# A change to a kernel

A Trainium2 kernel in raw Bass. Each change is traced through the code before it is run; then its result is given, and at the end why.

## The inputs

The reference program's inputs, by name, type and shape:

~~~text
x: float32 [625, 1024]
src: int32 [20625]
dst: int32 [20625]
edge_type_8: int32 [20625]
L0_gnn_weight: float32 [8, 1024, 1024]
L0_gnn_root: float32 [1024, 1024]
L0_gnn_bias: float32 [1024]
L0_gnn_w_gate: float32 [2048, 1024]
L0_gnn_b_gate: float32 [1024]
L0_ffn_weight_int8: int8 [1024, 1024]
L0_ffn_weight_scale: float32 [1024, 1]
L0_ffn_bias: float32 [1024]
L1_gnn_W: float32 [1024, 1024]
L1_gnn_b: float32 [1024]
L1_ffn_router_w: float32 [1024, 8]
L1_ffn_w1: float32 [8, 1024, 256]
L1_ffn_b1: float32 [8, 256]
L1_ffn_w2: float32 [8, 256, 1024]
L1_ffn_b2: float32 [8, 1024]
L1_ffn_sw1: float32 [1024, 256]
L1_ffn_sb1: float32 [256]
L1_ffn_sw2: float32 [256, 1024]
L1_ffn_sb2: float32 [1024]
~~~

## The kernel

This version passes the check below. Parts that the changes do not touch are left out, as marked.

~~~python
from contextlib import ExitStack
import numpy as np
import concourse.bass as bass
from concourse import mybir
F32 = mybir.dt.float32
F32R = mybir.dt.float32r
BF16 = mybir.dt.bfloat16
I32 = mybir.dt.int32
I8 = mybir.dt.int8
ALU = mybir.AluOpType
ACT = mybir.ActivationFunctionType
AX = mybir.AxisListType.X
N, D, R, E = 625, 1024, 8, 20625
P, C = 125, 5
NPAD = 626
# ... lines 16 to 22 left out
ACCN = 128 * 25008
EARLIER = 1024.0
# ... lines 25 to 34 stand in the diff
NB = 8
WINDOWS = (0, 4)
HALF = (slice(0, 512), slice(512, D))
# ... lines 38 to 40 left out
    def up(self, *events):
        self.n += self.step
        for ev in events:
            self.value_of[ev] = (self.sem, self.n)
        return self.sem, self.step
# ... lines 46 to 48 left out
    def wait_ge(self, sem, value):
        if self.had.get(id(sem), 0) < value:
            self.had[id(sem)] = value
            self.e.wait_ge(sem, value)
# ... lines 53 to 61 left out
class Banks:
# ... lines 63 to 65 left out
        self.turn, self.held, self.freed, self.of = 0, {}, [()] * NB, {}
    def take(self, name, *freed):
        while self.turn % NB in self.held.values():
            self.turn += 1
        b = self.turn % NB
        self.turn += 1
        self.held[name] = self.of[name] = b
        old = self.freed[b]
        self.freed[b] = freed or old
        return b, old
    def drop(self, *names):
        for name in names:
            del self.held[name]
def gnn_ffn_kernel(nc, x, src, dst, typ, w_root, w_rel, w_gate, w_gnn, w_e1, w_e2, w_s1, w_s2, w_int8,
                   rbias, gbias, wscale, fbias, nbias, router, b1, b2, out):
    hd = nc.dram_tensor("h_scratch", (R, 2, 128, C * 1024), F32, kind="Internal").ap()
    xed = nc.dram_tensor("xe_scratch", (NSP, D), F32, kind="Internal").ap()
# ... lines 83 to 88 left out
    with ExitStack() as ctx:
        def sb(name, shape, dt, where=ctx):
            return where.enter_context(nc.sbuf_tensor(name, shape, dt))
        phx = ExitStack()
        ZX = sb("ZX", [P, C, D], F32, phx)
        XLw = sb("XL", [128, C, D], F32, phx)
        phx.close()
# ... lines 96 to 102 stand in the diff
        xTh = sb("xTh", [128, 8, NPAD], F32R)
        xTl = sb("xTl", [128, 8, NPAD], F32R)
        sb("holex", [128, 2 * C * D - 16 * NPAD], F32)
        Uw = sb("U", [128, C, D], F32)
# ... lines 107 to 109 left out
        EOs = sb("EOs", [HC, 3, D], F32, phx)
# ... lines 111 to 114 left out
        BAw = sb("BA", [128, D], F32)
        BBw = sb("BB", [128, D], F32)
        U, XL, BA, BB = Uw[0:P], XLw[0:P], BAw[0:P], BBw[0:P]
        ident = sb("ident", [128, 128], F32)
        identb = sb("identb", [128, 128], BF16)
        onesf = sb("onesf", [128, 128], F32)
# ... lines 121 to 130 left out
        triu = sb("triu", [128, 128], F32)
        wt8 = sb("wt8", [P, 8], F32)
        dms = sb("dms", [P, 2 * C], F32)
        dms7 = sb("dms7", [P, 1], F32)
# ... lines 135 to 139 left out
        ps = ctx.enter_context(nc.psum_tensor("ps", [128, NB, 512], F32))
# ... lines 141 to 160 left out
        Z = sb("Z", [128, ACCN // 2048], F32, ph0)
# ... lines 162 to 172 left out
        X = sb("X", [P, C, D], F32, ph3)
# ... lines 174 to 184 left out
        gh = sb("gh", [P, C, D], F32R, ph5)
        gl = sb("gl", [P, C, D], F32R, ph5)
        ph5.close()
        ph6 = ExitStack()
        S7 = sb("S7", [HC, 2, N], F32R, ph6)
        ph6.close()
# ... lines 191 to 211 stand in the diff
        value_of, counts, known = {}, [], []
        def count(name, step=1):
            counts.append(Count(ctx.enter_context(nc.semaphore(name)), value_of, step))
            return counts[-1]
        def at(*event):
            return value_of[event] if known else value_of.get(event, (None, 0))
        product = count("products_done")
        a_hi, v_lo, p_lo = count("act_high_parts"), count("dve_low_parts"), count("pool_low_parts")
        a_row, v_row, p_row = count("act_done"), count("dve_done"), count("pool_done")
        a_out, v_out = count("act_evicted"), count("dve_evicted")
# ... lines 222 to 227 left out
        d_zero, d_slot = count("adj_zeroed", 16), count("slots_zeroed", 16)
        d_kr = [count(f"key_rows{i}", 16) for i in range(4)]
        d_acc = count("adj_added", 16)
        d_he = [count(f"h_out{i}", 16) for i in range(NHE)]
        d_adj = [count(f"adj_in{i}", 16) for i in range(2)]
        d_h = [count(f"h_in{i}", 16) for i in range(RT)]
# ... lines 234 to 239 stand in the diff
        d_g = [count(f"expert_back{i}", 16) for i in range(2 * C)]
        d_out = count("out_stored", 16)
        banks = Banks()
# ... lines 243 to 252 left out
        for hf in range(2):
# ... lines 254 to 260 left out
        for hf in range(2):
# ... lines 262 to 268 left out
        for n in range(8):
            if n < 6:
                group(w_e1[n + 1], 128, *[("e1", n + 1, t) for t in range(4)])
            group(w_e2[n], 128, *[("e2", n, t // 2, t % 2) for t in range(4)])
            if n == 6:
# ... lines 274 to 280 stand in the diff
        def high_parts(e, on, to, split):
            for i in range(split[0], min(to, len(tiles))):
# ... lines 283 to 288 left out
                e.copy(h, s).then_inc(*a_hi.up(("hi", i)))
# ... lines 290 to 295 left out
                    e.tensor_tensor(l, s, h.bitcast(F32), ALU.subtract).then_inc(*own.up(("lo", i)))
            split[0] = max(split[0], min(to, len(tiles)))
        adj_zeros = [accd.rearrange("(p a b) o -> p a (b o)", p=128, a=16)[:, a, :] for a in range(16)]
        zeros = []
# ... lines 300 to 309 left out
        adjacency = lambda r: accd[0:DUMMY, :].rearrange("(c p f) o -> p c (f o)", c=C, p=128)[:, :, r * N:(r + 1) * N]
        acr = [a[:].rearrange("p (c i) -> p c i", c=C) for a in acb]
        keep = [sm[:, 7, :], sm[:, 4, :]]
        whole, rest = whole_[:, 0:C, 0:N], rest_[:, 0:C, 0:N]
# ... lines 314 to 320 stand in the diff
            for r0, r1 in ((0, 128),) if c < C - 1 else ((0, 112), (112, P)):
                e.dma_start(to[r0:r1, c, :], x[c * P + r0:c * P + r1, :]).then_inc(*landed.up(*([event] if r1 >= P else [])))
        h_last = [("h_out", R - 1, hf, c) for hf in range(2) for c in range(C)]
        def sync(e, on):
            def load(g):
                source, rows, n = groups[g]
                name = next(k for k, i in tile.items() if tiles[i][0] == g)
                if g >= 2:
                    for i in range(len(tiles)):
                        if tiles[i][0] == g - 2:
                            on.wait_ge(*at("hi", i))
                            on.wait_ge(*at("lo", i))
                if name[0] == "gate" and g <= tiles[tile["gate", 0, 4]][0]:
                    on.wait_ge(*at("zx copied", 1))
                if g in (tiles[tile["e1", 2, 0]][0], tiles[tile["e2", 0, 0, 0]][0]):
                    on.wait_ge(*at("slots_in", 0, 1))
                e.dma_start(stage[0:rows, g % 2, 0:n * 512], source).then_inc(*d_group[g % 2].up(("loaded", g)))
            first = lambda *name: tiles[tile[name]][0]
            for i, a in enumerate((src, dst, typ)):
                e.dma_start(er[i][:], a.rearrange("(p t) -> p t", p=TK)).then_inc(*d_edge.up(("edges",)))
            x_rows(e, Uw, 0, d_x[0], ("x", 0))
            load(0)
            x_rows(e, Uw, 2, d_x[2], ("x", 2))
            x_rows(e, Uw, 4, d_x[4], ("x", 4))
# ... lines 345 to 350 stand in the diff
                if r >= 2:
                    on.wait_ge(*at("adj", r - 2))
                    on.wait_ge(*at("total", max(r - 2, 1)))
                e.dma_start(acr[r % 2], adjacency(r)).then_inc(*d_adj[r % 2].up(("acb", r)))
            def h_in(r, hf):
                for k in range(C):
# ... lines 357 to 359 left out
                    e.dma_start(ring[:, i % RT, :, :].bitcast(F32).rearrange("p a n -> p (a n)"), h_part(r, hf, k)).then_inc(*d_h[i % RT].up(("lo", i)))
            for g in range(2, first("gate", 0, 0)):
                load(g)
                if 12 <= g < 12 + len(zeros):
                    on.wait_ge(*at("Z"))
                    e.dma_start(*zeros[g - 12]).then_inc(*d_slot.up(("slot zero",)))
# ... lines 366 to 389 left out
            e.dma_start(BAw[:], wscale.partition_broadcast(128)).then_inc(*d_ba.up(("wscale",)))
            e.dma_start(BBw[:], fbias.partition_broadcast(128)).then_inc(*d_bb.up(("fbias",)))
            load(first("gnn", 1, 0))
            load(first("gnn", 1, 4))
            on.wait_ge(*at("ffn scaled", C - 1, 1))
            e.dma_start(BAw[:], nbias.partition_broadcast(128)).then_inc(*d_ba.up(("nbias",)))
# ... lines 396 to 402 stand in the diff
                for j in range(2):
                    s, (_, row) = (2 * n + j) % 3, xe_row(n, j)
                    for hf in range(2):
                        on.wait_ge(*at("eo", n, j, hf))
                    e.dma_start(eod[row:row + HC, :], EOs[:, s, :]).then_inc(*d_eo[s].up(("eo out", n, j)))
                for g in range(first("s1", 0) + 9 + 2 * n, first("s1", 0) + 11 + 2 * n):
                    if g < len(groups):
                        load(g)
            for c in range(C):
                for hf in range(2):
                    on.wait_ge(*at("y own", c, hf))
                    for rows in (slice(0, 112), slice(112, P)):
                        e.dma_start(out_v[rows, c, HALF[hf]], X[rows, c, HALF[hf]]).then_inc(*d_out.up(("out",)))
            on.wait_ge(*at("out"))
        def tensor(e, on):
# ... lines 418 to 478 left out
            for unit in range(R + 2):
                for hf in range(2):
                    freed = lambda c, unit=unit, hf=hf: ("u" if unit == 0 else "he", unit, c, hf) if unit else ("u", 0, c, hf)
                    first = unit_tile(unit, hf, 0)
# ... lines 483 to 508 left out
            for r in range(R):
                def also(k):
                    if k == 2:
                        counts(r)
                    if r == R - 1:
                        most_turned(k)
# ... lines 515 to 556 left out
            for c in range(C):
# ... lines 558 to 572 left out
                pair = [banks.take(("adj turn", c, v), ("at", c)) for v in range(2)]
# ... lines 574 to 585 left out
            by_chunk(("gnn", 1), tile["gnn", 1, 0], 8, x_stat, lambda c: ("g", c, 1), lambda c: (), nothing, nothing)
# ... lines 587 to 592 left out
            for c in range(C):
                for hf in range(2):
# ... lines 595 to 603 left out
                    ins.then_inc(*product.up(("sum", c, hf), ("gnn end",)))
# ... lines 605 to 607 left out
            def logits(v):
                v0, vn = HV[v]
                b, freed = banks.take(("logits", v), ("logits", v, "out"))
                on.wait_ge(*at("n4", "lo", (2, 4)[v], 1))
                on.wait_ge(*at("router low"))
                for ev in freed:
                    on.wait_ge(*at(*ev))
                for k in range(8):
                    for n, (s, m) in enumerate(((rwh, xTh), (rwl, xTh), (rwh, xTl))):
# ... lines 617 to 623 stand in the diff
                    for (f, v), (b, old) in took.items():
                        v0, vn = HV[v] if n == 8 else (0, CAP)
                        on.wait_ge(*at("lo", i0 + t4))
                        for ev in (*ready, *old):
                            on.wait_ge(*at(*ev))
                        for kk in range(2):
                            k = 2 * t4 + kk
                            ws = slice(kk * 256 + f * 128, kk * 256 + (f + 1) * 128)
                            for j, (a, m) in enumerate(((mh, th), (mh, tl), (ml, th))):
# ... lines 633 to 638 stand in the diff
                    q, _ = xe_row(n, j)
                    for k4 in range(2):
                        b, freed = banks.take(("slots", n, j, k4), ("xel", n, j, k4))
# ... lines 642 to 647 left out
                        ins.then_inc(*product.up(("slots turned", n, j, k4)))
# ... lines 649 to 651 left out
            def routed_out(n):
                freed = (lambda j, hf: ("own low", j, hf)) if n == 7 else (lambda j, hf: ("eo", n, j, hf))
                took = {(j, hf): banks.take(("out", n, j, hf), freed(j, hf)) for hf in range(2) for j in range(2)}
                for hf in range(2):
                    for k in range(2):
                        i = tile["e2", n, hf, k]
                        mh, ml = rh[:, i % RT, :], rl[:, i % RT, :]
                        for j in range(2):
                            b, old = took[j, hf]
                            on.wait_ge(*at("lo", i))
                            on.wait_ge(*at("hl", n, 1, 0))
                            for ev in old:
                                on.wait_ge(*at(*ev))
                            h, l = (v[:, n % 2, k, j * HC:(j + 1) * HC] for v in (hh, hl))
                            for q, (a, m) in enumerate(((h, mh), (h, ml), (l, mh))):
                                ins = e.matmul(ps[0:HC, b, :], a, m, start=k == 0 and q == 0, stop=k == 1 and q == 2)
                            ins.then_inc(*product.up(("out", n, j, hf, k), *([("used", i)] if j == 1 else [])))
                banks.drop(*[("out", n, j, hf) for j, hf in took])
            def second_biases(hf, chunks):
# ... lines 671 to 677 stand in the diff
                    banks.drop(("b2", c, hf))
            logits(0)
            turn("n4", C - 2, U, ("n4", "norm", C - 2))
            turn("n4", C - 1, U, ("n4", "norm", C - 1))
            logits(1)
            b, freed = banks.take(("logits turn",), ("logits copied",))
# ... lines 684 to 686 left out
                on.wait_ge(*at(*ev))
            for c in range(C):
# ... lines 689 to 714 stand in the diff
            second_biases(0, range(C))
            expert_turn(0)
            expert_turn(1)
            routed_in(0)
            for n in range(6):
                routed_in(n + 1)
                expert_turn(n + 2)
                if n == 4:
# ... lines 723 to 727 left out
                    for j in range(2):
                        for c in range(C):
                            o = ps[0:HC, trio[j][0], c * P:(c + 1) * P] if c < 4 else ps[0:HC, trio[2][0], j * P:(j + 1) * P]
                            ins = e.transpose(o, BB[:, c * CAP + j * HC:c * CAP + (j + 1) * HC], ident[0:P, 0:P])
# ... lines 732 to 742 stand in the diff
                for j in range(2):
                    on.wait_ge(*at("own low", j, hf))
                for ev in freed:
                    on.wait_ge(*at(*ev))
                for j in range(2):
                    i = own_tile(j, hf)
# ... lines 749 to 763 stand in the diff
            for r in range(R):
# ... lines 765 to 768 left out
                for o, n0, nn in ((b, 0, 314), (b_, 314, N - 314)):
# ... lines 770 to 807 left out
        def scalar(e, on):
            split = [0]
# ... lines 810 to 994 left out
            def routed_out(n):
                for t in range(4):
                    highs(tile["e2", n, t // 2, t % 2] + RT)
                if n == 7:
                    for hf in range(2):
                        for j in range(2):
                            i = own_tile(j, hf)
                            on.wait_ge(*at("out", 7, j, hf, 1))
                            on.wait_ge(*at("used", i - RT))
                            e.copy(rh[0:HC, i % RT, :], ps[0:HC, banks.of["out", 7, j, hf], :]).then_inc(*a_out.up(("own high", j, hf)))
                    return
                for j in range(2):
                    m = 2 * n + j
# ... lines 1008 to 1013 stand in the diff
            logits(0)
# ... lines 1015 to 1028 stand in the diff
            for n in range(6):
                routed_in(n + 1)
                slots(n + 2)
                if n == 4:
# ... lines 1033 to 1035 left out
                    for j in range(2):
                        e.copy(S7[:, j, 0:4 * P], ps[0:HC, banks.of["s7", j], 0:4 * P]).then_inc(*a_out.up(("S7", j)))
                    e.copy(S7[:, :, 4 * P:N], ps[0:HC, banks.of["s7", 2], 0:2 * P].rearrange("p (j n) -> p j n", j=2)).then_inc(*a_out.up(("S7", 2)))
                routed_out(n)
# ... lines 1040 to 1050 stand in the diff
            def stats(name, c, hf, source, *ready):
                for ev in ready:
                    on.wait_ge(*at(*ev))
                e.bn_stats(st[:, c, hf, :], source[:, c, HALF[hf]]).then_inc(*v_row.up((name, "stat", c, hf)))
# ... lines 1055 to 1333 left out
                e.tensor_tensor(U[:, c, HALF[hf]], ps[0:P, banks.of["gnn", hf, c], :], BA[:, HALF[hf]], ALU.add).then_inc(*v_out.up(("g", c, hf)))
# ... lines 1335 to 1347 left out
            for c in range(C):
                for hf in range(2):
                    on.wait_ge(*at("sum", c, hf))
                    on.wait_ge(*at("inverse root"))
                    e.scalar_tensor_tensor(out=X[:, c, HALF[hf]], in0=ps[0:P, banks.of["sum", c, hf], :], scalar=deg[:, 3, c:c + 1], in1=X[:, c, HALF[hf]],
                                           op0=ALU.mult, op1=ALU.add).then_inc(*v_out.up(("x3", c, hf)))
                    stats("n4", c, hf, X, ("x3", c, hf))
                    if hf == 1 and c > 1:
# ... lines 1356 to 1364 stand in the diff
            col = lambda i: gs[:, i, :].unsqueeze(2).broadcast_to([P, C, 8])
            wtb = wt8[:].unsqueeze(1).broadcast_to([P, C, 8])
            on.wait_ge(*at("logits copied"))
            e.tensor_reduce(gs[:, 0, :], ga[0][:], AX, ALU.max).then_inc(*v_row.up(("top",)))
            on.wait_ge(*at("top"))
            e.tensor_tensor(ga[1][:], ga[0][:], col(0), ALU.subtract).then_inc(*v_row.up(("centred",)))
            on.wait_ge(*at("exp"))
            e.tensor_reduce(gs[:, 1, :], ga[2][:], AX, ALU.add).then_inc(*v_row.up(("exp sum",)))
            on.wait_ge(*at("exp sum"))
            e.reciprocal(gs[:, 2, :], gs[:, 1, :]).then_inc(*v_row.up(("exp inverse",)))
# ... lines 1375 to 1390 left out
            e.tensor_tensor(ga[5][:], ga[3][:], MK[:, 0, :, :], ALU.mult).then_inc(*v_row.up(("gate 1",)))
            on.wait_ge(*at("gate 1"))
            e.tensor_tensor(ga[5][:], ga[3][:], ga[5][:], ALU.subtract).then_inc(*v_row.up(("gates left",)))
            first_max(1, ga[5][:], MK[:, 1, :, :], ("gates left",), ("masks",))
            def middle(n, v, hs, *over):
                v0, vn = HV[v] if n == 8 else (0, CAP)
                for f in range(2):
                    o, h, l = (t[:, f, v0:v0 + vn] for t in hs)
                    on.wait_ge(*at("hm", n, f, v))
                    for ev in over:
                        on.wait_ge(*at(*ev))
                    e.tensor_copy(h, o).then_inc(*v_row.up(("hh", n, f, v)))
# ... lines 1403 to 1409 stand in the diff
            e.tensor_copy(tot[:].rearrange("p a c n -> p (a c n)"), ps[0:P, b, 80:160]).then_inc(*v_out.up(("ranks copied",)))
            e.memset(off[:, :, 0, :], 0.0).then_inc(*v_row.up(("off", 0)))
            on.wait_ge(*at("ranks copied"))
# ... lines 1413 to 1418 left out
            e.scalar_tensor_tensor(out=ga[6][:], in0=pos[:, 0, :, :], scalar=float(CAP), in1=MK[:, 0, :, :], op0=ALU.is_lt, op1=ALU.mult).then_inc(
                *v_row.up(("kept 1",)))
            e.tensor_scalar(tot[:, 0, 0, :], off[:, 0, C, :], float(CAP), None, ALU.min).then_inc(*v_row.up(("taken",)))
# ... lines 1422 to 1424 left out
            e.scalar_tensor_tensor(out=ga[7][:], in0=pos[:, 1, :, :], scalar=float(CAP), in1=MK[:, 1, :, :], op0=ALU.is_lt, op1=ALU.mult).then_inc(
                *v_row.up(("kept 2",)))
            on.wait_ge(*at("kept 2"))
            on.wait_ge(*at("ws8"))
            e.tensor_tensor(sv[:].rearrange("p k c n -> p (k c) n"), pos[:].rearrange("p k c n -> p (k c) n"), ws8[:], ALU.add).then_inc(*v_row.up(("sv",)))
            on.wait_ge(*at("sv"))
            e.tensor_tensor(sv[:, 0], sv[:, 0], ga[6][:], ALU.mult).then_inc(*v_row.up())
            e.tensor_tensor(sv[:, 1], sv[:, 1], ga[7][:], ALU.mult).then_inc(*v_row.up(("sv kept",)))
            on.wait_ge(*at("sv kept"))
# ... lines 1434 to 1446 stand in the diff
            middle(8, 1, (hsm, hsh, hsl))
            e.tensor_tensor(ga[0][:], ga[3][:], ga[6][:], ALU.mult).then_inc(*v_row.up())
            e.tensor_tensor(ga[1][:], ga[3][:], ga[7][:], ALU.mult).then_inc(*v_row.up(("g kept",)))
            on.wait_ge(*at("g kept"))
            e.tensor_reduce(gs[:, 5, :], ga[0][:], AX, ALU.add).then_inc(*v_row.up())
            e.tensor_reduce(gs[:, 6, :], ga[1][:], AX, ALU.add).then_inc(*v_row.up(("g12",)))
            on.wait_ge(*at("g12"))
            e.tensor_tensor(gs[:, 7, :], gs[:, 5, :], gs[:, 6, :], ALU.add).then_inc(*v_row.up(("denominator",)))
            on.wait_ge(*at("denominator"))
            e.tensor_scalar(gs[:, 7, :], gs[:, 7, :], float(np.finfo(np.float32).eps), None, ALU.max).then_inc(*v_row.up(("denominator 2",)))
            on.wait_ge(*at("denominator 2"))
            e.reciprocal(gs[:, 8, :], gs[:, 7, :]).then_inc(*v_row.up(("denominator 3",)))
            on.wait_ge(*at("denominator 3"))
            e.tensor_tensor(gs[:, 5, :], gs[:, 5, :], gs[:, 8, :], ALU.mult).then_inc(*v_row.up())
            e.tensor_tensor(gs[:, 6, :], gs[:, 6, :], gs[:, 8, :], ALU.mult).then_inc(*v_row.up(("g12 scaled",)))
            on.wait_ge(*at("g12 scaled"))
# ... lines 1463 to 1470 stand in the diff
                for cc in range(C):
                    on.wait_ge(*at("x plus fbias", cc))
                e.tensor_scalar(BB[:, c * CAP:(c + 1) * CAP], BA[:, 0:CAP], p7[:, c:c + 1], None, ALU.is_equal).then_inc(*v_row.up(("T7",)))
            for hf in range(2):
                for c in range(C):
                    on.wait_ge(*at("shared", hf, c))
                    on.wait_ge(*at("x3", c, hf))
                    on.wait_ge(*at("n4", "norm", c))
                    e.scalar_tensor_tensor(out=X[:, c, HALF[hf]], in0=ps[0:P, banks.of["shared", hf, c], :], scalar=0.1, in1=X[:, c, HALF[hf]],
                                           op0=ALU.mult, op1=ALU.add).then_inc(*v_out.up(("y shared", c, hf)))
            def second_biases(hf, chunks):
                for c in chunks:
                    on.wait_ge(*at("b2", c, hf))
                    on.wait_ge(*at("y shared", c, hf))
                    e.tensor_tensor(X[:, c, HALF[hf]], X[:, c, HALF[hf]], ps[0:P, banks.of["b2", c, hf], :], ALU.add).then_inc(*v_out.up(("y b2", c, hf)))
            def slots(n):
                for j in range(2):
                    for k4 in range(2):
                        ks, cols = slice(4 * k4, 4 * k4 + 4), slice(j * HC, (j + 1) * HC)
                        on.wait_ge(*at("xeh", n, j, k4))
                        e.tensor_tensor(xel[:, n % 2, ks, cols], ps[:, banks.of["slots", n, j, k4], 0:4 * HC].rearrange("p (k n) -> p k n", k=4),
                                        xeh[:, n % 2, ks, cols].bitcast(F32), ALU.subtract).then_inc(*v_out.up(("xel", n, j, k4)))
# ... lines 1493 to 1496 left out
            def routed_out(n):
                for t in range(4):
                    lows(tile["e2", n, t // 2, t % 2] + RT)
            def combine(c, k):
                on.wait_ge(*at("back", 2 * c + k))
                on.wait_ge(*at("comb"))
                for hf in range(2):
# ... lines 1504 to 1510 stand in the diff
            slots(1)
            routed_in(0)
            for n in range(6):
# ... lines 1514 to 1540 stand in the diff
                on.wait_ge(*at(*ev))
            for r in range(R):
# ... lines 1543 to 1549 left out
                e.tensor_scalar(crow[:, 314:N], ps[0:1, banks.of["many", 6], 0:N - 314], 1.0, None, ALU.max).then_inc(*f_dve.up(("f crow", r)))
# ... lines 1551 to 1583 left out
        def pool(e, on):
            split = [0]
            lows = lambda to: low_parts(e, on, to, split, p_lo)
            loose = dict(allow_small_or_imprecise_dtypes=True)
            e.memset(onesf[:], 1.0).then_inc(*p_row.up(("ones",)))
            on.wait_ge(*at("ones"))
            e.affine_select(out=ident[:], in_=onesf[:], pattern=[[-1, 128]], compare_op=ALU.is_equal, fill=0.0, base=0,
                            channel_multiplier=1).then_inc(*p_row.up(("ident",)))
            e.memset(Z[:], 0.0).then_inc(*p_row.up(("Z",)))
            e.memset(later[:], 1.0).then_inc(*p_row.up(("later ones",)))
            on.wait_ge(*at("later ones"))
            e.affine_select(out=later[:], in_=later[:], pattern=[[1, (2 * TG - 1) * 128]], compare_op=ALU.is_ge, fill=EARLIER, base=(1 - TG) * 128,
                            channel_multiplier=-1).then_inc(*p_row.up(("later",)))
            e.iota(dum[:], pattern=[[128, TG]], base=DUMMY, channel_multiplier=1, **loose).then_inc(*p_row.up(("dum",)))
            e.affine_select(out=triu[:], in_=onesf[:], pattern=[[1, 128]], compare_op=ALU.is_gt, fill=0.0, base=0,
# ... lines 1599 to 1605 stand in the diff
                on.wait_ge(*at("Z"))
                e.dma_start(place, Z[:]).then_inc(*d_zero.up(("adj zero",)))
# ... lines 1608 to 1615 left out
            for c in range(C):
                on.wait_ge(*at("total", R - 1))
                e.tensor_tensor(part_of(Atot, c, c), part_of(Atot, c, c), ident[0:P, 0:P], ALU.add).then_inc(*p_row.up(("self loops",)))
# ... lines 1619 to 1632 left out
            for c in range(C):
                on.wait_ge(*at("n2", "norm", c))
                on.wait_ge(*at("fbias"))
                e.tensor_tensor(X[:, c, :], X[:, c, :], BB[:], ALU.add).then_inc(*p_row.up(("x plus fbias", c)))
            on.wait_ge(*at("w8"))
            on.wait_ge(*at("gate", 1, C - 1))
            e.tensor_copy(Wb[:, 0, :], W8a[:, 0, :].bitcast(I8)).then_inc(*p_row.up(("wb", 0)))
            split[0] = G0 + 2
            for c in range(C):
                if c < C - 1:
                    for hf in range(2):
                        on.wait_ge(*at("ffn scaled", c, hf))
                        on.wait_ge(*at("x plus fbias", c))
                        e.tensor_tensor(X[:, c, HALF[hf]], X[:, c, HALF[hf]], U[:, c, HALF[hf]], ALU.add).then_inc(*p_row.up(("x2", c, hf)))
                lows(G0 + 2 + 2 * min(c + 1, 4))
# ... lines 1648 to 1658 stand in the diff
                for k in range(2):
# ... lines 1660 to 1666 stand in the diff
                    on.wait_ge(*at("filled"))
                    if n >= 2:
                        on.wait_ge(*at("slots turned", n - 2, j, 1))
                    e.dma_start(U[0:HC, q, :], xed[row:row + HC, :]).then_inc(*d_xe[q].up(("slots_in", n, j)))
            for n in range(8):
                slots_in(n)
            for i, g in enumerate(gathered):
                c, k = divmod(i, 2)
                for n, j in ((5, 1), (6, 0), (6, 1)):
                    on.wait_ge(*at("eo out", n, j))
# ... lines 1677 to 1686 stand in the diff
            for r in range(R):
                if r:
# ... lines 1689 to 1691 left out
                for hf in range(2):
                    for way in (5, 6):
                        for k in range(C):
# ... lines 1695 to 1699 left out
                            e.dma_start(Hf[:], h[:, 0:512]).then_inc(*d_fh.up(("f h high", r, hf, way, k)))
# ... lines 1701 to 1742 left out
def _layout(i):
    i = {k: np.asarray(v) for k, v in i.items()}
# ... lines 1745 to 1747 left out
    def up(w):
        return w.reshape(-1, 8, 128, 256).transpose(0, 2, 1, 3).reshape(-1, 128, 2048)
# ... lines 1750 to 1756 stand in the diff
        "w_rel": np.concatenate([square(w) for w in i["L0_gnn_weight"]]),
        "w_gate": square(i["L0_gnn_w_gate"]),
# ... lines 1759 to 1761 left out
        "w_int8": i["L0_ffn_weight_int8"].T.reshape(8, 128, D).transpose(1, 0, 2).reshape(128, 8 * D),
# ... lines 1763 to 1778 left out
~~~

## The check

Each version is built for the chip and then run in the instruction-level simulator with its race detector on. The run must end, and the outputs must be finite and agree with the reference within bounds. A version can fail by a data race, a semaphore race, a deadlock, NaN or inf, wrong values, a read of memory that it has not written, or a refusal by the build. The simulator fills memory that was never written with NaN and refuses most reads of bytes that still belong to an earlier tile.

## Change 1, to the kernel above

~~~diff
--- before.py
+++ after.py
@@ -25,10 +25,11 @@
 CAP = 196
 HC = CAP // 2
 NS = 8 * CAP
-NSP = NS + 2 * N
+NSP = NS + 2 * C * 128
 NS7 = 7 * CAP
 EPS = 1e-5
 MAGIC = 12582912.0
+K2 = 73
 RT = 10
 SW = 2048
 NHE = 6
@@ -96,7 +97,7 @@
         xeh = sb("xeh", [128, 2, 8, CAP], F32R, phx)
         xel = sb("xel", [128, 2, 8, CAP], F32R, phx)
         phx.close()
-        G = sb("G", [P, 2 * C, D], F32, phx)
+        G = sb("G", [128, 2 * C, D], F32, phx)
         phx.close()
         whole_, rest_ = (sb(n, [P, 8, NPAD], F32, phx) for n in ("whole", "rest"))
         phx.close()
@@ -191,21 +192,22 @@
         ph6 = ExitStack()
         hsm, hsh, hsl = (sb(n, [128, 2, NPAD], t, ph6) for n, t in (("hsm", F32), ("hsh", F32R), ("hsl", F32R)))
         hm, hh, hl = (sb(n, [128, 2, 2, CAP], t, ph6) for n, t in (("hm", F32), ("hh", F32R), ("hl", F32R)))
-        SI = sb("SI", [P, 2, C], I32, ph6)
-        SI7 = sb("SI7", [P, 2, C], I32, ph6)
+        SI = sb("SI", [128, 2, C], I32, ph6)
+        SI7 = sb("SI7", [128, 2, C], I32, ph6)
         ws8 = sb("ws8", [P, 2 * C, 8], F32, ph6)
         p7 = sb("p7", [P, 2 * C], F32, ph6)
         sv = sb("sv", [P, 2, C, 8], F32, ph6)
         sif = sb("sif", [P, 2 * C], F32, ph6)
-        b2s = sb("b2s", [9, D], F32, ph6)
-        cT = sb("cT", [9, N], F32, ph6)
+        b2s = sb("b2s", [K2, D], F32R, ph6)
+        cT = sb("cT", [K2, N], F32R, ph6)
         ga = [sb(f"ga{i}", [P, C, 8], F32, ph6) for i in range(8)]
         gs = sb("gs", [P, 10, C], F32, ph6)
         MK = sb("MK", [P, 2, C, 8], F32, ph6)
         tot = sb("tot", [P, 2, C, 8], F32, ph6)
         off = sb("off", [P, 2, C + 1, 8], F32, ph6)
         pos = sb("pos", [P, 2, C, 8], F32, ph6)
-        comb = sb("comb", [P, C, 9], F32, ph6)
+        comb = sb("comb", [P, C, K2], F32, ph6)
+        combh = sb("combh", [P, C, 9], F32R, ph6)
         ph6.close()
         lgT = BA[0:8, 0:N]
         cn = st[:].rearrange("p c a b -> p (c a b)")[:, 0:R * C].rearrange("p (r c) -> p r c", r=R)
@@ -234,6 +236,7 @@
         d_xl = count("x_again", 16)
         d_fa, d_fh, d_gr = (count(f"{n}", 16) for n in ("many_adj", "many_h", "rest_in"))
         d_sm, d_b2, d_w8 = count("router_in", 16), count("b2_in", 16), count("int8_in", 16)
+        d_lane = count("lanes_padded", 16)
         d_sc = count("slots_filled", 16)
         d_xe = [count(f"slots_in{i}", 16) for i in range(4)]
         d_eo = [count(f"expert_out{i}", 16) for i in range(3)]
@@ -274,7 +277,7 @@
                 group(w_e1[7], 128, *[("e1", 7, t) for t in range(4)])
         unit_tile = lambda unit, hf, k: tile[("root", hf, k) if unit == 0 else ("rel", unit - 1, hf, k) if unit <= R else ("zx", hf, k)]
         G0, S1 = tile["gnn", 0, 0], tile["s1", 0]
-        pool_lo = [*range(G0 + 2, G0 + 10), *range(S1 + 2, S1 + 8)]
+        pool_lo = [*range(G0 + 2, G0 + 10)]
         def places(i):
             g, t, rows = tiles[i]
             return stage[0:rows, g % 2, t * 512:(t + 1) * 512], rh[0:rows, i % RT, :], rl[0:rows, i % RT, :]
@@ -314,7 +317,8 @@
         part_of = lambda t, i, j: t[:, i, j * P:(j + 1) * P]
         pairs = [(i, j) for i in range(C) for j in range(i)]
         swaps = lambda c: [(i, j) for a, b in pairs[2 * c:2 * c + 2] for i, j in ((a, b), (b, a))] + [(c, c)]
-        gathered = [U[:, i, :] for i in range(C)] + [G[:, i, :] for i in range(7, 10)] + [BA[:], BB[:]]
+        gathered = [Uw[:, i, :] for i in range(C)] + [G[:, i, :] for i in range(7, 10)] + [BAw[:], BBw[:]]
+        own_order = [(0, 0), (1, 0), (0, 1), (1, 1), (2, 0), (2, 1), (3, 0), (3, 1), (4, 0), (4, 1)]
         xe_row = lambda n, j: (2 * (n % 2) + j, n * CAP + j * HC)
         own_tile = lambda j, hf: len(tiles) + 2 * j + hf
         def x_rows(e, to, c, landed, event):
@@ -345,6 +349,8 @@
             load(1)
             e.dma_start(BAw[:], rbias.partition_broadcast(128)).then_inc(*d_ba.up(("rbias",)))
             e.dma_start(BBw[:], gbias.partition_broadcast(128)).then_inc(*d_bb.up(("gbias",)))
+            on.wait_ge(*at("Z"))
+            e.dma_start(Uw[P:128, C - 1, :], Z[0:128 - P, 0:D]).then_inc(*d_lane.up(("lanes of none",)))
             def adjacency_in(r):
                 on.wait_ge(*at("added", TILES - 1))
                 on.wait_ge(*at("slot zero"))
@@ -396,7 +402,7 @@
             for g in range(first("s1", 0), first("s1", 0) + 4):
                 load(g)
             on.wait_ge(*at("gnn end"))
-            e.dma_start(b2s[:], b2).then_inc(*d_b2.up(("b2",)))
+            e.dma_start(EOs[0:K2, 0, :], b2).then_inc(*d_b2.up(("b2",)))
             for g in range(first("s1", 0) + 4, first("s1", 0) + 9):
                 load(g)
             for n in range(7):
@@ -617,7 +623,7 @@
                         ins = e.matmul(ps[0:8, b, 0:vn], s[:, k, :], m[:, k, v0:v0 + vn], start=k == 0 and n == 0, stop=k == 7 and n == 2)
                 ins.then_inc(*product.up(("logits", v)))
                 banks.drop(("logits", v))
-            def expert_in(n, halves, i0, th, tl, ready, freed, closes):
+            def expert_in(n, halves, i0, th, tl, ready, freed, closes, also=None):
                 took = {(f, v): banks.take(("in", n, f, v), freed(f, v)) for f in range(2) for v in halves}
                 for t4 in range(4):
                     mh, ml = rh[:, (i0 + t4) % RT, :], rl[:, (i0 + t4) % RT, :]
@@ -633,6 +639,8 @@
                                 ins = e.matmul(ps[:, b, 0:vn], a[:, ws], m[:, k, v0:v0 + vn], start=k == 0 and j == 0, stop=k == 7 and j == 2)
                         done = [("used", i0 + t4)] if closes and f == 1 else []
                         ins.then_inc(*product.up(("in", n, f, v, t4), *done))
+                    if also:
+                        also(t4)
                 banks.drop(*[("in", n, f, v) for f, v in took])
             def expert_turn(n):
                 for j in range(2):
@@ -671,7 +679,8 @@
                 for c in chunks:
                     b, freed = banks.take(("b2", c, hf), ("y b2", c, hf))
                     on.wait_ge(*at("cT"))
-                    on.wait_ge(*at("b2"))
+                    on.wait_ge(*at("b2 high"))
+                    on.wait_ge(*at("b2 low"))
                     for ev in freed:
                         on.wait_ge(*at(*ev))
                     e.matmul(ps[0:P, b, :], cT[:, c * P:(c + 1) * P], b2s[:, HALF[hf]], start=True, stop=True).then_inc(*product.up(("b2", c, hf)))
@@ -689,26 +698,29 @@
                 ins = e.transpose(ps[0:P, b, 8 * c:8 * c + 8], lgT[:, c * P:(c + 1) * P], ident[0:8, 0:8])
             ins.then_inc(*product.up(("logits turned",)))
             banks.drop(("logits turn",))
-            b, freed = banks.take(("rank",), ("ranks copied",))
-            shared = lambda v, closes: expert_in(8, (v,), S1, xTh, xTl, (("n4", "lo", C - 1, 1), ("pad again",)), lambda f, v: ("hm", 8, f, v), closes)
+            def ranks(t4):
+                if t4 == 2:
+                    b, freed = banks.take(("rank",), ("ranks copied",))
+                    m = MK[:].rearrange("p a c n -> p (a c n)")
+                    on.wait_ge(*at("masks"))
+                    on.wait_ge(*at("triu"))
+                    for ev in freed:
+                        on.wait_ge(*at(*ev))
+                    e.matmul(ps[0:P, b, 0:80], triu[0:P, 0:P], m, start=True, stop=True)
+                    e.matmul(ps[0:P, b, 80:160], onesf[0:P, 0:P], m, start=True, stop=True).then_inc(*product.up(("ranks",)))
+                    banks.drop(("rank",))
+            shared = lambda v, closes: expert_in(8, (v,), S1, xTh, xTl, (("n4", "lo", C - 1, 1), ("pad again",)), lambda f, v: ("hm", 8, f, v), closes,
+                                                 None if v else ranks)
             shared(0, False)
-            m = MK[:].rearrange("p a c n -> p (a c n)")
-            on.wait_ge(*at("masks"))
-            on.wait_ge(*at("triu"))
-            for ev in freed:
-                on.wait_ge(*at(*ev))
-            e.matmul(ps[0:P, b, 0:80], triu[0:P, 0:P], m, start=True, stop=True)
-            e.matmul(ps[0:P, b, 80:160], onesf[0:P, 0:P], m, start=True, stop=True).then_inc(*product.up(("ranks",)))
-            banks.drop(("rank",))
             shared(1, True)
             for hf in range(2):
                 by_tile(("shared", hf), tile["s2", hf, 0], 2, hs_stat, lambda c: ("y shared", c, hf), (("hl", 8, 1, 0), ("hl", 8, 1, 1)))
             pair = [banks.take(("comb", v), ("cT half", v)) for v in range(2)]
-            on.wait_ge(*at("comb"))
+            on.wait_ge(*at("comb low"))
             for ev in (*pair[0][1], *pair[1][1]):
                 on.wait_ge(*at(*ev))
             for c in range(C):
-                o = ps[0:9, pair[0][0], c * P:(c + 1) * P] if c < 4 else ps[0:9, pair[1][0], 0:P]
+                o = ps[0:K2, pair[0][0], c * P:(c + 1) * P] if c < 4 else ps[0:K2, pair[1][0], 0:P]
                 ins = e.transpose(o, comb[:, c, :], ident[0:P, 0:P])
             ins.then_inc(*product.up(("comb turned",)))
             banks.drop(("comb", 0), ("comb", 1))
@@ -732,11 +744,11 @@
                     ins.then_inc(*product.up(("T7 turned",)))
                     banks.drop(*[("s7", v) for v in range(3)])
                 routed_out(n)
+                if n < C:
+                    second_biases(1, (n,))
             routed_out(6)
             routed_in(7)
-            second_biases(1, range(3))
             routed_out(7)
-            second_biases(1, range(3, C))
             def own(c, hf):
                 b, freed = banks.take(("own", c, hf), ("y own", c, hf))
                 on.wait_ge(*at("S7", 2))
@@ -749,15 +761,9 @@
                     for v in (rh, rl):
                         ins = e.matmul(ps[0:P, b, :], S7[:, j, c * P:(c + 1) * P], v[0:HC, i % RT, :], start=j == 0 and v is rh, stop=j == 1 and v is rl)
                 ins.then_inc(*product.up(("own", c, hf)))
-            own(0, 0)
-            own(1, 0)
-            own(0, 1)
-            for c in range(C):
-                if c:
-                    own(c, 1)
-                    if c + 1 < C:
-                        own(c + 1, 0)
-                banks.drop(("own", c, 0), ("own", c, 1))
+            for c, hf in own_order:
+                own(c, hf)
+                banks.drop(("own", c, hf))
         def many_products(e, on, freed):
             for ev in [*many_starts, *freed]:
                 on.wait_ge(*at(*ev))
@@ -1008,6 +1014,7 @@
                     for hf in range(2):
                         on.wait_ge(*at("out", n, j, hf, 1))
                         on.wait_ge(*at("gnn end"))
+                        on.wait_ge(*at("b2 low"))
                         if m >= 3:
                             on.wait_ge(*at("eo out", (m - 3) // 2, (m - 3) % 2))
                         e.copy(EOs[:, m % 3, HALF[hf]], ps[0:HC, banks.of["out", n, j, hf], :]).then_inc(*a_out.up(("eo", n, j, hf)))
@@ -1015,14 +1022,16 @@
             turned("n4", C - 2, xTh)
             turned("n4", C - 1, xTh)
             logits(1)
+            on.wait_ge(*at("b2"))
+            e.copy(b2s[:], EOs[0:K2, 0, :]).then_inc(*a_row.up(("b2 high",)))
             on.wait_ge(*at("centred"))
             e.activation(ga[2][:], ga[1][:], ACT.Exp).then_inc(*a_row.up(("exp",)))
             highs(S1 + RT)
             silu(8, 0, hsm, ("gnn end",))
             silu(8, 1, hsm, ("gnn end",))
             on.wait_ge(*at("comb turned"))
-            e.copy(cT[:, 0:4 * P], ps[0:9, banks.of["comb", 0], 0:4 * P]).then_inc(*a_out.up(("cT half", 0)))
-            e.copy(cT[:, 4 * P:N], ps[0:9, banks.of["comb", 1], 0:P]).then_inc(*a_out.up(("cT half", 1), ("cT",)))
+            e.copy(cT[:, 0:4 * P], ps[0:K2, banks.of["comb", 0], 0:4 * P]).then_inc(*a_out.up(("cT half", 0)))
+            e.copy(cT[:, 4 * P:N], ps[0:K2, banks.of["comb", 1], 0:P]).then_inc(*a_out.up(("cT half", 1), ("cT",)))
             slots(0)
             slots(1)
             routed_in(0)
@@ -1040,11 +1049,6 @@
             routed_out(6)
             routed_in(7)
             routed_out(7)
-            for c in range(1, C):
-                g = gathered[2 * c + 1]
-                on.wait_ge(*at("back", 2 * c + 1))
-                on.wait_ge(*at("comb"))
-                e.activation(g, g, ACT.Copy, scale=gs[:, 6, c:c + 1]).then_inc(*a_row.up(("back scaled", c)))
         def vector(e, on):
             split = [0]
             lows = lambda to: low_parts(e, on, to, split, v_lo)
@@ -1356,9 +1360,12 @@
                         turned("n4", c - 2, xTh, xTl)
                 begin("n4", c)
                 finish("n4", c, X, c < C - 1, ("g low", c, 0), ("g low", c, 1))
-            lows(S1 + 8)
+            lows(S1 + 4)
             turned("n4", C - 2, xTh, xTl)
             turned("n4", C - 1, xTh, xTl)
+            lows(S1 + 6)
+            on.wait_ge(*at("b2 high"))
+            e.tensor_tensor(b2s[32:41, :], EOs[32:41, 0, :], b2s[32:41, :].bitcast(F32), ALU.subtract).then_inc(*v_row.up(("b2 low",)))
             on.wait_ge(*at("logits turned"))
             on.wait_ge(*at("gnn end"))
             e.tensor_copy(ga[0][:], ps[0:P, banks.of["logits turn",], 0:40].rearrange("p (c n) -> p c n", c=C)).then_inc(*v_out.up(("logits copied",)))
@@ -1403,7 +1410,6 @@
                     on.wait_ge(*at("hh", n, f, v))
                     e.tensor_tensor(l, o, h.bitcast(F32), ALU.subtract).then_inc(*v_row.up(("hl", n, f, v)))
             lows(S1 + RT)
-            middle(8, 0, (hsm, hsh, hsl), ("gnn end",))
             on.wait_ge(*at("ranks"))
             b = banks.of["rank",]
             e.tensor_copy(pos[:].rearrange("p a c n -> p (a c n)"), ps[0:P, b, 0:80]).then_inc(*v_out.up(("pos copied",)))
@@ -1434,13 +1440,15 @@
             e.tensor_reduce(sif[:], sv[:].rearrange("p k c n -> p (k c) n"), AX, ALU.add).then_inc(*v_row.up(("slot",)))
             on.wait_ge(*at("slot"))
             on.wait_ge(*at("dms"))
-            e.tensor_tensor(SI[:].rearrange("p k c -> p (k c)"), sif[:], dms[:], ALU.add).then_inc(*v_row.up(("SI",)))
+            on.wait_ge(*at("lanes"))
+            e.tensor_tensor(SI[0:P].rearrange("p k c -> p (k c)"), sif[:], dms[:], ALU.add).then_inc(*v_row.up(("SI",)))
+            middle(8, 0, (hsm, hsh, hsl), ("gnn end",))
             on.wait_ge(*at("SI"))
             e.tensor_reduce(sif[:], sv[:, :, :, 0:7].rearrange("p k c n -> p (k c) n"), AX, ALU.add).then_inc(*v_row.up(("slot 7",)))
             on.wait_ge(*at("slot 7"))
             e.tensor_tensor(sif[:], sif[:], dms[:], ALU.add).then_inc(*v_row.up(("slot 7 or none",)))
             on.wait_ge(*at("slot 7 or none"))
-            e.tensor_scalar(SI7[:].rearrange("p k c -> p (k c)"), sif[:], dms7[:, 0:1], None, ALU.min).then_inc(*v_row.up(("SI7",)))
+            e.tensor_scalar(SI7[0:P].rearrange("p k c -> p (k c)"), sif[:], dms7[:, 0:1], None, ALU.min).then_inc(*v_row.up(("SI7",)))
             e.tensor_tensor(p7[:].unsqueeze(2), sv[:].rearrange("p k c n -> p (k c) n")[:, :, 7:8], dms[:].unsqueeze(2), ALU.add).then_inc(*v_row.up(("p7s",)))
             on.wait_ge(*at("p7s"))
             e.tensor_tensor(p7[:, 0:C], p7[:, 0:C], p7[:, C:2 * C], ALU.min).then_inc(*v_row.up(("p7",)))
@@ -1463,8 +1471,14 @@
             e.tensor_tensor(ga[0][:], ga[6][:], col(5), ALU.mult).then_inc(*v_row.up())
             e.tensor_tensor(ga[1][:], ga[7][:], col(6), ALU.mult).then_inc(*v_row.up(("comb parts",)))
             on.wait_ge(*at("comb parts"))
+            on.wait_ge(*at("comb zeros"))
             e.tensor_tensor(comb[:, :, 0:8], ga[0][:], ga[1][:], ALU.add).then_inc(*v_row.up())
             e.memset(comb[:, :, 8:9], 0.1).then_inc(*v_row.up(("comb",)))
+            on.wait_ge(*at("comb"))
+            e.tensor_copy(combh[:], comb[:, :, 0:9]).then_inc(*v_row.up(("comb high",)))
+            e.tensor_copy(comb[:, :, 32:41], comb[:, :, 0:9]).then_inc(*v_row.up())
+            on.wait_ge(*at("comb high"))
+            e.tensor_tensor(comb[:, :, 64:K2], comb[:, :, 0:9], combh[:].bitcast(F32), ALU.subtract).then_inc(*v_row.up(("comb low",)))
             for c in range(C):
                 on.wait_ge(*at("p7"))
                 on.wait_ge(*at("slot numbers"))
@@ -1504,7 +1518,7 @@
                     on.wait_ge(*at("y b2", c, hf))
                 if k:
                     on.wait_ge(*at("y back", c, 0))
-                e.scalar_tensor_tensor(out=X[:, c, :], in0=gathered[2 * c + k], scalar=gs[:, 5 + k, c:c + 1], in1=X[:, c, :],
+                e.scalar_tensor_tensor(out=X[:, c, :], in0=gathered[2 * c + k][0:P], scalar=gs[:, 5 + k, c:c + 1], in1=X[:, c, :],
                                        op0=ALU.mult, op1=ALU.add).then_inc(*v_row.up(("y back", c, k)))
             second_biases(0, range(C))
             slots(0)
@@ -1514,27 +1528,29 @@
                 routed_in(n + 1)
                 slots(n + 2)
                 routed_out(n)
+                if n < C:
+                    second_biases(1, (n,))
             routed_out(6)
             routed_in(7)
-            second_biases(1, range(3))
+            routed_out(7)
             combine(0, 0)
-            combine(0, 1)
-            routed_out(7)
             for hf in range(2):
+                combine(hf, 1 - hf)
                 for j in range(2):
                     i = own_tile(j, hf)
                     on.wait_ge(*at("own high", j, hf))
                     e.tensor_tensor(rl[0:HC, i % RT, :], ps[0:HC, banks.of["out", 7, j, hf], :], rh[0:HC, i % RT, :].bitcast(F32), ALU.subtract).then_inc(
                         *v_out.up(("own low", j, hf)))
-            second_biases(1, range(3, C))
-            for c in range(C):
-                if c + 1 < C:
-                    combine(c + 1, 0)
-                for hf in range(2):
-                    on.wait_ge(*at("own", c, hf))
-                    on.wait_ge(*at("y back", c, 1))
-                    on.wait_ge(*at("comb"))
-                    e.scalar_tensor_tensor(out=X[:, c, HALF[hf]], in0=ps[0:P, banks.of["own", c, hf], :], scalar=comb[:, c, 7:8], in1=X[:, c, HALF[hf]],
+            for c, hf in own_order:
+                if (c, hf) == (1, 0):
+                    combine(1, 1)
+                elif c > 1 and hf == 0:
+                    combine(c, 0)
+                    combine(c, 1)
+                on.wait_ge(*at("own", c, hf))
+                on.wait_ge(*at("y back", c, 1))
+                on.wait_ge(*at("comb"))
+                e.scalar_tensor_tensor(out=X[:, c, HALF[hf]], in0=ps[0:P, banks.of["own", c, hf], :], scalar=comb[:, c, 7:8], in1=X[:, c, HALF[hf]],
                                            op0=ALU.mult, op1=ALU.add).then_inc(*v_out.up(("y own", c, hf)))
         def many_vector(e, on):
             for ev in many_starts:
@@ -1599,7 +1615,7 @@
                             channel_multiplier=-1).then_inc(*p_row.up(("triu",)))
             e.iota(wt8[:], pattern=[[-1, 8]], base=8, channel_multiplier=0, **loose).then_inc(*p_row.up(("wt8",)))
             e.iota(dms7[:], pattern=[[0, 1]], base=NS7, channel_multiplier=1, **loose).then_inc(*p_row.up())
-            e.iota(dms[:], pattern=[[P, 2 * C]], base=NS, channel_multiplier=1, **loose).then_inc(*p_row.up(("dms",)))
+            e.iota(dms[:], pattern=[[128, 2 * C]], base=NS, channel_multiplier=1, **loose).then_inc(*p_row.up(("dms",)))
             for c in range(C):
                 on.wait_ge(*at("x", c))
             for place in adj_zeros:
@@ -1648,11 +1664,11 @@
             on.wait_ge(*at("flag"))
             with e.If(e.value_load(many[0:1, 0:1])):
                 rest_pool(e, Waiter(e))
-            split[0] = S1 + 2
-            for c in range(2, C):
-                lows(S1 + 2 + 2 * (c - 1))
             on.wait_ge(*at("gnn end"))
-            e.iota(ws8[:], pattern=[[-P, 2 * C], [CAP, 8]], base=-NS, channel_multiplier=-1, **loose).then_inc(*p_row.up(("ws8",)))
+            e.memset(comb[:], 0.0).then_inc(*p_row.up(("comb zeros",)))
+            e.iota(SI[:].rearrange("p k c -> p (k c)"), pattern=[[128, 2 * C]], base=NS, channel_multiplier=1).then_inc(*p_row.up())
+            e.iota(SI7[:].rearrange("p k c -> p (k c)"), pattern=[[0, 2 * C]], base=NS7, channel_multiplier=1).then_inc(*p_row.up(("lanes",)))
+            e.iota(ws8[:], pattern=[[-128, 2 * C], [CAP, 8]], base=-NS, channel_multiplier=-1, **loose).then_inc(*p_row.up(("ws8",)))
             on.wait_ge(*at("logits turned"))
             e.iota(BA[:, 0:CAP], pattern=[[1, CAP]], base=NS7, channel_multiplier=0, **loose).then_inc(*p_row.up(("slot numbers",)))
             for c in range(C):
@@ -1660,7 +1676,8 @@
                     on.wait_ge(*at("SI"))
                     on.wait_ge(*at("n4", "norm", c))
                     on.wait_ge(*at("slot zero"))
-                    e.indirect_dma_start(xed, bass.IndirectOffsetOnAxis(ap=SI[:, k, c:c + 1], axis=0), U[:, c, :], None).then_inc(*d_sc.up(("filled",)))
+                    on.wait_ge(*at("lanes of none"))
+                    e.indirect_dma_start(xed, bass.IndirectOffsetOnAxis(ap=SI[:, k, c:c + 1], axis=0), Uw[:, c, :], None).then_inc(*d_sc.up(("filled",)))
             def slots_in(n):
                 for j in range(2):
                     q, row = xe_row(n, j)
@@ -1677,10 +1694,6 @@
                 for ev in (("slots turned", 6, 1, 1), ("slots turned", 7, 1, 1), ("in", 8, 1, 1, 3), ("T7 turned",), ("SI7",), ("slot zero",)):
                     on.wait_ge(*at(*ev))
                 e.indirect_dma_start(g, None, eod, bass.IndirectOffsetOnAxis(ap=SI7[:, k, c:c + 1], axis=0)).then_inc(*d_g[i].up(("back", i)))
-            for c in range(1, C):
-                on.wait_ge(*at("back scaled", c))
-                on.wait_ge(*at("y back", c, 0))
-                e.tensor_tensor(X[:, c, :], X[:, c, :], gathered[2 * c + 1], ALU.add).then_inc(*p_row.up(("y back", c, 1)))
         def many_pool(e, on):
             for ev in many_starts:
                 on.wait_ge(*at(*ev))
@@ -1750,7 +1763,9 @@
     def down(w):
         return w.reshape(-1, 2, 128, 2, 512).transpose(0, 2, 3, 1, 4).reshape(-1, 128, 2048)
     b1 = np.concatenate([i["L1_ffn_b1"], i["L1_ffn_sb1"][None]]).reshape(9, 2, 128).transpose(2, 0, 1).reshape(128, 18)
-    b2 = np.concatenate([i["L1_ffn_b2"], i["L1_ffn_sb2"][None]])
+    b2 = np.zeros((K2, D), np.float32)
+    for row in (0, 32, 64):
+        b2[row:row + 9] = np.concatenate([i["L1_ffn_b2"], i["L1_ffn_sb2"][None]])
     a = {
         "x": i["x"], "src": i["src"], "dst": i["dst"], "typ": i["edge_type_8"],
         "w_root": square(i["L0_gnn_root"]),
~~~

### Trace

1. Hunks, in the diff's order.
   - Constants: NSP goes from NS+1250 to NS+1280, and K2 = 73.
   - Shapes: G, SI and SI7 take 128 partitions. b2s and cT become [73, ...] F32R. comb widens to 73 columns, and combh is new.
   - New semaphore count d_lane.
   - pool_lo loses S1+2..S1+7.
   - gathered uses Uw, G and BAw/BBw over 128 rows. own_order is new.
   - Sync: a zero DMA into Uw[125:128, 4]. b2 now lands in EOs[0:73, 0].
   - Tensor: ranks move inside expert_in, second_biases waits on two new events, comb transposes to 73 rows, second_biases(1) is spread over n, and own drops its banks singly.
   - Scalar: a wait on b2 low before eo, a new b2 high copy, and the scaling of gathered rows is removed.
   - Vector: lows(S1+8) becomes lows(S1+4) and lows(S1+6), then b2 low. middle(8,0) moves, the comb split is added, and the combine order changes.
   - Pool: its shared lows go, comb zeros and lane iotas arrive, the scatter is 128 rows, and its adds are removed.
   - Host: b2 is replicated at rows 0, 32 and 64.

2. Scatter indices. SI lanes start as 1568+128i+p. For i = 0 and p = 127 this gives 1695; for i = 9 and p = 127 it gives 2847, and NSP = 1568+1280 = 2848, so it is in bounds. Lanes 125..127 keep that value, since vector writes SI[0:P] after `on.wait_ge(*at("lanes"))`. ws8 steps by -128 and dms by +128, so the subtraction and addition cancel. Rows are distinct.

3. Are rows 125..127 of Uw written before the scatter reads them? x_rows loads 128 rows for c = 0..3 and 125 rows for c = 4. The new DMA fills Uw[125:128, 4] from Z after `at("Z")`, and pool waits on "lanes of none". Z is [128, 1563], so 1024 columns fit. The bytes have a writer.

4. Gather. SI7 lanes 125..127 hold 1372+125..127, up to 1499. The declaration of eod is left out, so its row bound cannot be checked here; no verdict rests on it.

5. Mathematics of the bias product. comb columns 0..8 and 32..40 hold comb, and 64..72 hold comb minus combh. The F32R copy into cT rounds these. b2s rows 0..8 and 64..72 hold the high part, and rows 32..40 the low part. The sum is hi·hi + hi·lo + lo·hi. Gap columns are zero by `e.memset(comb[:], 0.0)`, ordered by "comb zeros"; gap rows of b2 are zero from the host. The low write uses partitions 32..40 in all three operands, one start quadrant. This closes.

6. Does anything overwrite staged b2 in EOs slot 0? The first eo copy has m = 0 and now waits `at("b2 low")`, which itself follows "b2 high". HC = 98 exceeds 73 rows. This closes.

7. Combine order on vector. combine(0,0); hf = 0 gives combine(0,1); hf = 1 gives combine(1,0); then combine(1,1) comes at (1,0), and both k for c = 2, 3, 4. Each k = 1 waits on `y back c 0`. Removing the scalar and pool work leaves "y back",c,1 with vector as producer for every c. Second_biases(1) covers n = 0..4 before all of these. own_order appears on tensor and vector alike.

8. ranks run at t4 = 2 of shared(0) and wait on masks. Masks need logits, exp and vector work, none of which needs the product of shared(0). The move of middle(8,0) after SI is consistent with this: middle waits on hm from a silu that follows shared(0).

9. Next, the chain to b2 high. Vector now runs `lows(S1 + 4)`, the turns, `lows(S1 + 6)`, then `on.wait_ge(*at("b2 high"))`. With pool_lo cut to G0+2..G0+9, the low parts of S1+6 and S1+7 belong to vector and are made only in `lows(S1 + RT)`, printed much later, after b2 low.

10. What does b2 high need? Scalar waits `at("b2")`. The b2 DMA is on sync, printed after `for g in range(first("s1", 0), first("s1", 0) + 4): load(g)`. Each load(g) waits hi and lo of every tile of group g-2.

11. Which tiles are in group s1+1? Stage has 2048 columns, four tiles of 512, and `up` and `down` on the host yield rows of 2048. expert_in takes four tiles from S1, and s2 has two halves of two tiles. The group calls for s1 and s2 are left out. Every printed expert group has four tiles, and the same host layout applies. On that reading group s1 is tiles S1..S1+3 and group s1+1 is tiles S1+4..S1+7.

12. A count check supports it. With groups s1, s2, e1_0, e1_1, the fifth is e2_0, the first in this stretch whose load waits on "slots_in". b2 is issued just before it, at +4. Group +8 is then e2_1, whose last ring slot needs tile S1+17, a tile of out(0); the next loads come after eo(0). The cadence fits.

13. Run it by hand.
   - load(s1+0) and load(s1+1) need gnn tiles only.
   - load(s1+2) needs lo of S1..S1+3, which lows(S1+4) gives.
   - load(s1+3) needs lo of S1+4..S1+7. lows(S1+6) gives S1+4 and S1+5; S1+6 and S1+7 are missing.
   - Sync stops there, so the b2 DMA is never issued. Scalar stops at "b2", and vector stops at "b2 high", before lows(S1+RT).

14. Could another engine supply those two low parts? Before the change pool made S1+2..S1+7 through the loop `lows(S1 + 2 + 2 * (c - 1))`, independently of vector. That loop and the pool_lo entries are both deleted. The Trainium skill, in its architecture page, describes engines as independent streams that synchronise through semaphores; its hang page names an unsatisfiable set of waits as a usual cause. Nothing printed breaks the cycle.

15. Weighing. The cycle is sync load(s1+3) → vector low S1+6 → scalar b2 high → sync b2 DMA, and it holds on every schedule given four-tile groups. The eod bound in step 4 is only possible and comes later, since gathers follow the expert work. The forecast is a hang, with the left-out group calls as the remaining uncertainty.

Verdict before the run: it deadlocks (chance of passing: 12 in 100).

### Result

The version deadlocked.

~~~text
DeadlockException: Deadlock detected!
simulate(): machine quiescent with 64 timeline(s) still parked — deadlock:
  core 0 I-10821: parked on SemWait { wait: SyncWait { sync_type: semaphore, id: 154, ant_name: Some("b2_in"), wait_mode: sem_ge_imm, wait_value: Some(16), wait_reg: None }, receive_overhead_ns: 8 }
  core 0 I-13375: parked on SemWait { wait: SyncWait { sync_type: semaphore, id: 104, ant_name: Some("act_done"), wait_mode: sem_ge_imm, wait_value: Some(92), wait_reg: None }, receive_overhead_ns: 7 }
[cut]
~~~

## Trying a fix

Steps 9 to 13 found it: the wait on `b2_in` for 16 is the b2 wait, and the one on `act_done` for 92 is likely `b2 high`. The cut message names neither engine. The b2 DMA must precede the load gated by lows S1+6 and S1+7.

~~~diff
--- before.py
+++ after.py
@@ -400,9 +400,9 @@
             on.wait_ge(*at("ffn scaled", C - 1, 1))
             e.dma_start(BAw[:], nbias.partition_broadcast(128)).then_inc(*d_ba.up(("nbias",)))
-            for g in range(first("s1", 0), first("s1", 0) + 4):
+            for g in range(first("s1", 0), first("s1", 0) + 3):
                 load(g)
             on.wait_ge(*at("gnn end"))
             e.dma_start(EOs[0:K2, 0, :], b2).then_inc(*d_b2.up(("b2",)))
-            for g in range(first("s1", 0) + 4, first("s1", 0) + 9):
+            for g in range(first("s1", 0) + 3, first("s1", 0) + 9):
                 load(g)
             for n in range(7):
~~~

The b2 DMA now follows three loads, whose last needs lows only through S1+3, which `lows(S1 + 4)` makes. It still waits for `gnn end`, and every load is kept once, in order. The fourth load may wait for `lows(S1 + RT)` without holding b2. The risks are an unprinted reader of the EOs bytes and a high part of S1+5 that scalar makes only after exp; both look unlikely, though later faults may have been hidden. Chance of passing: 77 in 100.

The patched version passed the check.

The pass confirms that b2 issued after three loads lets the run end; the patched version was not run on a chip. It cures the cycle and takes nothing of the change back. The fourth load now stands behind `gnn end`, but its low parts already follow vector's own wait for that event. "must precede" is too strong: `lows(S1 + 8)` ahead of vector's `b2 high` wait would also supply them, if scalar's left-out highs reach S1+7 by then.

## Why change 1 failed

The rule comes from the code: an engine issues its waits in program order, so a wait cannot be met by work that the same engine issues behind it, nor by work elsewhere that depends on that work. In the earlier passing kernel the b2 DMA stood at the same place, but only tensor's late `second_biases` waited on it, and Pool made the low parts without it. A chip would hang too: the hang page lists unsatisfiable semaphore waits as a cause.

The trace in hindsight. The forecast was right, and by the real cause. Steps 9 to 11 and 13 decided it. Step 12 has a false label: "Group +8 is then e2_1". With e2_0 at +4, the printed loop gives e1_2, e2_1, e1_3, e2_2, so e2_1 is +6 and +8 is e2_2; the cycle does not depend on it. Step 11 inferred the s1 and s2 groups from left-out calls; the parked waits and the pass of the patched version agree with it. The `eod` bound that step 4 left open concerns lines the patched version keeps unchanged, so its pass shows no refusal there in the simulator.

To carry over. When a copy that another engine waits on is queued behind staged loads, list the tile parts that each load ahead of it waits for and check that none is made only behind a wait that needs the copy, directly or through another engine. Do this again when those parts move from one engine to another.
